# A change to a kernel

A Trainium2 kernel in raw Bass. Each change is traced through the code before it is run; then its result is given, and at the end why.

## The kernel

This version passes the check below. Parts that the changes do not touch are left out, as marked.

~~~python
import concourse.bass as bass
from concourse import mybir
from contextlib import ExitStack
def gated_block(nc, x, token_ids, ctx_w, g_xattn, g_ffn, gate_w, gate_b, val_w, val_b, out_w, out_b, out):
    f32, f16, bf16 = mybir.dt.float32, mybir.dt.float16, mybir.dt.bfloat16
    i32, u32 = mybir.dt.int32, mybir.dt.uint32
    ALU, ACT, AX = mybir.AluOpType, mybir.ActivationFunctionType, mybir.AxisListType
    P = 128
    B, S, D = x.shape
    N = B * S
    E = ctx_w.shape[0]
    H = gate_w.shape[0]
    KD = D // P
    TILES = N // P
    UNITS = TILES + E - 1
    COLS = N // P
    PER_EXPERT = 25000 // E
    HC = H // D
    G = H // P
    EPS = 1e-5
    MAGIC = 12582912.0
    H_SCALE, W_SCALE, GU_SCALE = 64.0, 256.0, 4.0
    QMAX = 127.0
    CEIL = MAGIC * P
    OFF = 2 * N
    XG, XT = 5, 4
    MEAN, RSTD, TOKEN, ROW = D, D + 1, D + 2, D + 3
    EARLY = 2
    BEFORE_EARLY = UNITS - 3
    W_SLOT = 8
    GAMMA_SLOT = (4, 8, 12)
    PAIRS = 3 * G // 2
# ... lines 33 to 35 left out
    x1_rows = nc.dram_tensor("x1_rows", (N, ROW), f32, kind="Internal").ap()
    ctx = ExitStack()
    with ctx:
        def sb(name, shape, dt):
            return ctx.enter_context(nc.sbuf_tensor(name, shape, dt))
        def sem(name):
            return ctx.enter_context(nc.semaphore(name))
        raw = sb("raw", [P, 3 * G, D], f32)
        raw_flat = raw[:, :, :].rearrange("p g d -> p (g d)")
        tern = sb("tern", [P, 3 * G, D], bf16)
        w_hi = sb("w_hi", [P, E * KD, D], f16)
        w_lo = sb("w_lo", [P, E * KD, D], f16)
# ... lines 48 to 51 left out
        hT_hi, hT_lo, guT_hi, guT_lo = (turned[:, i, :] for i in range(4))
# ... lines 53 to 64 left out
        mean_var = sb("mean_var", [P, 2], f32)
        rstd = sb("rstd", [P, 1], f32)
        bn6 = sb("bn6", [P, 2, 6], f32)
        halves = sb("halves", [P, 2], f32)
        magic = sb("magic", [P, 2], f32)
        gates = sb("gates", [P, 2], f32)
        tanh_g = sb("tanh_g", [P, 2], f32)
        y_scale = sb("y_scale", [P, 1], f32)
        abs_sum = sb("abs_sum", [P, PAIRS], f32)
        gam = sb("gam", [P, 3], f32)
        inv_gam = sb("inv_gam", [P, 3], f32)
        out_gam = sb("out_gam", [P, 1], f32)
        gam_sum = sb("gam_sum", [P, 3], f32)
        var_eps = sb("var_eps", [P, 2], f32)
        one = sb("one", [P, 1], f32)
        route = x1_sb[:, 0, :]
        ge = route[:, 0:3 * COLS].rearrange("p (k c) -> p k c", k=3)
        tokf = route[:, 48:64]
        ceiled = route[:, 64:68]
        raised = route[:, 68:72]
        base = route[:, 72:76]
        place = route[:, 80:144].rearrange("p (c e) -> p c e", e=E)
        place_m = route[:, 144:208].rearrange("p (c e) -> p c e", e=E)
        slot_f = route[:, 208:224]
        unit_a = route[:, 224:240]
        unit_f = route[:, 240:256]
        row_f = route[:, 256:272]
        absent = route[:, 272:272 + UNITS]
        padding = route[:, 76:80]
        shift = route[:, 300:300 + 3 * UNITS].rearrange("p (k u) -> p k u", k=3)
        place_of = route[:, 360:360 + UNITS]
# ... lines 96 to 104 left out
        def area(n, dt=f32):
            v = raw_flat[:, at[0]:at[0] + n]
            at[0] += n
            return v if dt == f32 else v.bitcast(dt)
# ... lines 109 to 121 left out
        row_at = area(XT)
        assert at[0] <= G * D * 2
        z = area(2 * H).rearrange("p (b d) -> p b d", b=2)
        z_frees = -(-at[0] // (2 * D))
        y_out = area(2 * D).rearrange("p (b d) -> p b d", b=2)
        assert at[0] <= 3 * G * D
        bank = [ctx.enter_context(nc.psum_tensor(f"bank{i}", [P, D], f32)) for i in range(8)]
        hT_ps, a_ps, guT_ps, y_ps = bank[0:4]
        wT_ps = [bank[4][:, :].bitcast(bf16), bank[5][:, :].bitcast(bf16)]
        small = bank[6]
        prefix_ps = small[:, 0:(COLS + 1) * E]
        perm_ps = small[:, 128:128 + UNITS]
        gam_ps = bank[7]
        ctx_order = (1, 2, 3, 4, 5, 7, 0, 1, 2, 3, 4, 5, 7, 2, 3, 4)
        ctx_bank = [bank[n] for n in ctx_order]
        g_ps, v_ps = bank[0:2], bank[2:4]
        ziT_ps = wT_ps
        xiT_ps = bank[6][:, :].bitcast(bf16)[:, 0:D]
        o_ps = bank[7]
        tok_loaded, gates_loaded = sem("tok_loaded"), sem("gates_loaded")
        ctx_loaded = [sem(f"ctx_loaded{e}") for e in range(E)]
        raw_loaded = [sem(f"raw_loaded{n}") for n in range(12)]
        consts_made, consts32, consts16 = sem("consts_made"), sem("consts32"), sem("consts16")
        mask_made, prefix_done, hot_made, perm_done = sem("mask_made"), sem("prefix_done"), sem("hot_made"), sem("perm_done")
        route_step, gather_ready, scatter_ready, experts_ready = (
            sem("route_step"), sem("gather_ready"), sem("scatter_ready"), sem("experts_ready"))
        row_loaded, named = [sem(f"row_loaded{n}") for n in range(XT)], sem("named")
        unit_hot_made, silu_first = sem("unit_hot_made"), sem("silu_first")
        ctxT_done, whi_made, wlo_made = sem("ctxT_done"), sem("whi_made"), sem("wlo_made")
        tanh_made, yscale_made = sem("tanh_made"), sem("yscale_made")
        gathered = [sem(f"gathered{n}") for n in range(XG)]
        scattered = [sem(f"scattered{n}") for n in range(2)]
        rstd_made = sem("rstd_made")
        unit_bn, unit_aggr, x1_bn, x1_stats, eps_added, x1_ready = (
            sem("unit_bn"), sem("unit_aggr"), sem("x1_bn"), sem("x1_stats"), sem("eps_added"), sem("x1_ready"))
        h_made, hT_done, hThi_made, hTlo_made = sem("h_made"), sem("hT_done"), sem("hThi_made"), sem("hTlo_made")
        a_done, silu_made, gu_made = sem("a_done"), sem("silu_made"), sem("gu_made")
        guT_done, guThi_made, guTlo_made = sem("guT_done"), sem("guThi_made"), sem("guTlo_made")
        y_done, x1_made = sem("y_done"), sem("x1_made")
        abs_summed, gam_done, gam_step, gam_made = sem("abs_summed"), sem("gam_done"), sem("gam_step"), sem("gam_made")
        rounded, signed, wT_done, wT_kept = sem("rounded"), sem("signed"), sem("wT_done"), sem("wT_kept")
        bias_loaded = sem("bias_loaded")
        x1_loaded = [sem(f"x1_loaded{n}") for n in range(XT)]
        xn_made, x_step, xs_made, xq_made, xi_made, xiT_done, xiT_kept = (
            sem("xn_made"), sem("x_step"), sem("xs_made"), sem("xq_made"), sem("xi_made"), sem("xiT_done"), sem("xiT_kept"))
        g_done, v_done, g_made, v_made, s_made, z_made = (
            sem("g_done"), sem("v_done"), sem("g_made"), sem("v_made"), sem("s_made"), sem("z_made"))
        zmax_made, z_step, zs_made, zq_made, zi_made, ziT_done, ziT_kept = (
            sem("zmax_made"), sem("z_step"), sem("zs_made"), *([sem(f"{name}{half}") for half in range(2)] for name in (
                "zq_made", "zi_made", "ziT_done", "ziT_kept")))
        xs2_made, zs2_made, outgam_made = sem("xs2_made"), sem("zs2_made"), sem("outgam_made")
        o_done, o_made, biased, stored = sem("o_done"), sem("o_made"), sem("biased"), [sem("stored0"), sem("stored1")]
        block = ctx.enter_context(nc.Block())
        def flat(ap):
            return ap.rearrange("p a b -> p (a b)")
        @block.sync
        def _(sp):
            sp.dma_start(tok[:, :], tok_v).then_inc(tok_loaded, 16)
            for e in range(E):
                sp.dma_start(raw[:, 2 * G + KD * e:2 * G + KD * (e + 1), :],
                             ctx_w[e, :, :].rearrange("(c p) d -> p c d", p=P)).then_inc(ctx_loaded[e], 16)
            sp.dma_start(gates[:, 0:1], g_xattn.partition_broadcast(P)).then_inc(gates_loaded, 16)
            sp.dma_start(gates[:, 1:2], g_ffn.partition_broadcast(P)).then_inc(gates_loaded, 16)
            for q in range(XG):
                sp.wait_ge(gathered[q], 16)
            for n in range(12):
                if n >= XG:
                    sp.wait_ge(gathered[n % XG], 16 * (n // XG + 1))
                m, q = n // 4, n % 4
                if m < 2:
                    w = (gate_w, val_w)[m]
                    rows = w[q * 4 * P:(q + 1) * 4 * P, :].rearrange("(g p) d -> p g d", p=P)
                    sp.dma_start(raw[:, m * G + 4 * q:m * G + 4 * q + 4, :], rows).then_inc(raw_loaded[n], 16)
                else:
                    if q == 0:
                        sp.wait_ge(ctxT_done, E * KD)
                    for k in range(KD):
                        cols = out_w[k * P:(k + 1) * P, q * 4 * P:(q + 1) * 4 * P].rearrange("p (g m) -> p g m", m=P)
                        sp.dma_start(raw[:, 2 * G + 4 * q:2 * G + 4 * q + 4, k * P:(k + 1) * P], cols).then_inc(raw_loaded[n], 16)
# ... lines 201 to 204 left out
            def stored_units(count):
                for n in range(2):
                    sp.wait_ge(scattered[n], 16 * ((count + 1 - n) // 2))
            def load_rows(t, n):
                sp.dma_start(x1_in[:, n, :], x1_rows[bass.ds(t * P, P), :]).then_inc(x1_loaded[n], 16)
            def load_tokens(t, n):
                sp.dma_start(row_at[:, n:n + 1], x1_rows[bass.ds(t * P, P), TOKEN:ROW],
                             allow_slow_non_contiguous=True).then_inc(row_loaded[n], 16)
            stored_units(BEFORE_EARLY)
            for t in range(EARLY):
# ... lines 215 to 230 left out
        def _(pool):
            nc.gpsimd.memset(one[:, :], 1.0).then_inc(consts32, 1)
            nc.gpsimd.memset(mask[:, COLS, :], 0.0).then_inc(consts16, 1)
            nc.gpsimd.memset(ones16[:, :], 1.0).then_inc(consts16, 1)
            nc.gpsimd.memset(before16[:, :], 1.0).then_inc(consts_made, 1)
            pool.wait_ge(consts_made, 1)
            nc.gpsimd.affine_select(out=before16[:, :], in_=before16[:, :], compare_op=ALU.is_gt, fill=0.0,
                                    base=0, pattern=[[1, P]], channel_multiplier=-1).then_inc(consts16, 1)
            nc.gpsimd.memset(ident32[:, :], 0.0).then_inc(consts_made, 1)
            pool.wait_ge(consts_made, 2)
            nc.gpsimd.affine_select(out=ident32[:, :], in_=ident32[:, :], compare_op=ALU.not_equal, fill=1.0,
                                    base=0, pattern=[[-1, P]], channel_multiplier=1).then_inc(consts_made, 1)
            for ap, pattern, first, step in ((iota_unit, [[P, UNITS]], 0, 0), (iota_id, [[1, COLS]], 1, COLS),
                                             (iota_place, [[P, UNITS]], 0, 1), (iota_col, [[1, P]], 0, 0)):
                nc.gpsimd.iota(ap, pattern=pattern, base=first, channel_multiplier=step,
                               allow_small_or_imprecise_dtypes=True).then_inc(consts32, 1)
            for ap, value in ((halves[:, 0:1], -0.5), (halves[:, 1:2], EPS),
                              (magic[:, 0:1], MAGIC), (magic[:, 1:2], -MAGIC), (ones32[:, :], 1.0)):
                nc.gpsimd.memset(ap, value).then_inc(consts32, 1)
            pool.wait_ge(consts_made, 3)
            nc.gpsimd.tensor_copy(ident16[:, :], ident32[:, :]).then_inc(consts16, 1)
            def gather(j):
                if j >= XG:
                    pool.wait_ge(x1_made, j - XG + 1)
                nc.gpsimd.indirect_dma_start(
                    out=xg[:, j % XG, :], out_offset=None, in_=x_rows,
                    in_offset=bass.IndirectOffsetOnAxis(ap=gather_at[:, j:j + 1], axis=0)).then_inc(gathered[j % XG], 16)
            def scatter(j):
                if j == 0:
                    pool.wait_ge(scatter_ready, 1)
                if j == BEFORE_EARLY:
                    for t in range(EARLY):
                        pool.wait_ge(x1_loaded[t], 16)
                        pool.wait_ge(row_loaded[t], 16)
                pool.wait_ge(named, j + 1)
                pool.wait_ge(x1_ready, j + 1)
                nc.gpsimd.indirect_dma_start(
                    out=x1_rows, out_offset=bass.IndirectOffsetOnAxis(ap=scatter_at[:, j:j + 1], axis=0),
# ... lines 269 to 271 left out
            def rstd_of(var, to, kind, stats, n, made):
                pool.wait_ge(stats, n + 1)
                if n:
                    pool.wait_ge(made, n)
                eps = var_eps[:, kind:kind + 1]
                nc.gpsimd.tensor_tensor(eps, var, halves[:, 1:2], ALU.add).then_inc(eps_added, 1)
                eps_adds[0] += 1
                pool.wait_ge(eps_added, eps_adds[0])
                nc.gpsimd.tensor_tensor(to, eps, halves[:, 0:1], ALU.pow).then_inc(made, 1)
            def unit_rstd(j):
                rstd_of(mean_var[:, 1:2], rstd[:, :], 0, unit_aggr, j, rstd_made)
            def x1_rstd(j):
                column = x1_sb[:, j % 2, RSTD:RSTD + 1]
                rstd_of(column, column, 1, x1_stats, j, x1_ready)
                nc.gpsimd.tensor_copy(x1_sb[:, j % 2, TOKEN:ROW].bitcast(u32), gather_at[:, j:j + 1]).then_inc(named, 1)
            def round_pair(p):
                m = p // (G // 2)
                if p % (G // 2) == 0:
                    pool.wait_ge(gam_made, m + 1)
                    for q in range(4):
                        pool.wait_ge(raw_loaded[4 * m + q], 16 if m < 2 else 16 * KD)
                w = flat(raw[:, 2 * p:2 * p + 2, :])
                nc.gpsimd.tensor_scalar(w, w, inv_gam[:, m:m + 1], magic[:, 0:1], ALU.mult, ALU.add).then_inc(rounded, 1)
            pool.wait_ge(consts32, 10)
            pool.wait_ge(gather_ready, 1)
            for j in range(XG):
                gather(j)
            for j in range(2):
                unit_rstd(j)
            for j in range(UNITS + 2):
                if j + 2 < UNITS:
                    unit_rstd(j + 2)
                if j >= 2:
                    x1_rstd(j - 2)
                    scatter(j - 2)
                if XG <= j + XG - 1 < UNITS:
                    gather(j + XG - 1)
                if W_SLOT <= j + 1 < W_SLOT + PAIRS // 2:
                    round_pair(2 * (j + 1 - W_SLOT))
                    round_pair(2 * (j + 1 - W_SLOT) + 1)
            def zi_free(u):
                for half in range(2):
                    pool.wait_ge(ziT_done[half], u)
            def unshift_z(u, half):
                pool.wait_ge(consts32, 10)
                pool.wait_ge(zq_made[half], u)
                a, b = half * H // 2, (half + 1) * H // 2
                nc.gpsimd.tensor_scalar(zi[:, a:b], zq[:, a:b], magic[:, 1:2], one[:, 0:1],
                                        ALU.add, ALU.mult).then_inc(zi_made[half], 1)
            def z_chunk(t, c):
                pool.wait_ge(s_made, HC * t + c + 1)
                pool.wait_ge(v_made, HC * t + c + 1)
                nc.gpsimd.tensor_tensor(flat(z[:, bass.ds(t % 2, 1), c * D:(c + 1) * D]), s_post[:, c % 2, :],
                                        v_pre[:, c % 2, :], ALU.mult).then_inc(z_made, 1)
            def add_bias(t):
                pool.wait_ge(xn_made, t + 1)
                v = flat(x1_in[:, bass.ds(t % XT, 1), 0:D])
                nc.gpsimd.tensor_tensor(v, v, bias_o, ALU.add).then_inc(biased, 1)
            def store(former, n):
                pool.wait_ge(consts32, 10)
                pool.wait_ge(o_made, former)
                nc.gpsimd.indirect_dma_start(
                    out=out_rows, out_offset=bass.IndirectOffsetOnAxis(ap=row_at[:, n:n + 1].bitcast(u32), axis=0),
                    in_=y_out[:, n % 2, :], in_offset=None).then_inc(stored[n % 2], 16)
            def slot(t, n, before=True, before2=True, after=True, unit=True, last=False):
                dynamic = not isinstance(t, int)
                t = pool.snap(t) if dynamic else t
                former = pool.snap(t - 1) if dynamic else t - 1
                if unit:
                    z_chunk(t, 0)
                if after and before:
                    add_bias(t + 1)
                if unit:
                    z_chunk(t, 1)
                if before2:
                    zi_free(former)
                if unit:
                    z_chunk(t, 2)
                if before:
                    unshift_z(t, 0)
                if unit and not last:
                    z_chunk(t, 3)
                if before and not last:
                    unshift_z(t, 1)
                if before2:
                    store(former, (n - 2) % XT)
            pool.wait_ge(signed, z_frees)
            slot(0, 0, before=False, before2=False)
            pool.wait_ge(z_step, 1)
            add_bias(0)
            add_bias(1)
# ... lines 363 to 365 left out
            with pool.Fori(1, TILES // XT - 1) as r:
                for n in range(XT):
                    slot(r * XT + n, n)
            for n in range(XT):
                slot(TILES - XT + n, n, after=(n < XT - 1), last=(n == XT - 1))
            store(TILES - 1, XT - 2)
            store(TILES, XT - 1)
        @block.tensor
        def _(pe):
            pe.wait_ge(consts16, 3)
            pe.wait_ge(mask_made, 1)
            mask_flat = flat(mask[:, :, :])
            nc.tensor.matmul(prefix_ps, before16[:, :], mask_flat, start=True, stop=False)
            for s in range(1, COLS + 1):
                last = nc.tensor.matmul(prefix_ps[:, s * E:], ones16[:, :], mask_flat[:, 0:(COLS + 1 - s) * E],
                                        start=False, stop=(s == COLS))
            last.then_inc(prefix_done, 1)
            def ctx_group(n):
                e, kd = n // KD, n % KD
                if n == 0:
                    pe.wait_ge(consts_made, 3)
                if kd == 0:
                    pe.wait_ge(ctx_loaded[e], 16)
                if ctx_order[n] in ctx_order[:n]:
                    former = max(i for i in range(n) if ctx_order[i] == ctx_order[n])
                    pe.wait_ge(wlo_made, former + 1)
                for c in range(KD):
                    last = nc.tensor.transpose(ctx_bank[n][:, c * P:(c + 1) * P],
                                               raw[:, 2 * G + KD * e + c, kd * P:(kd + 1) * P], ident32[:, :])
                last.then_inc(ctxT_done, 1)
            for n in range(4):
                ctx_group(n)
            pe.wait_ge(unit_hot_made, 1)
            for c in range(COLS):
                pe.wait_ge(hot_made, c + 1)
                last = nc.tensor.matmul(perm_ps, row_hot[:, c, :], unit_hot[:, 1, c, :],
                                        start=(c == 0), stop=(c == COLS - 1))
            last.then_inc(perm_done, 1)
            for n in range(4, E * KD - 2):
                ctx_group(n)
            def turn_h(j):
                pe.wait_ge(h_made, j + 1)
                for k in range(KD):
                    last = nc.tensor.transpose(hT_ps[:, k * P:(k + 1) * P], h_sb[:, k * P:(k + 1) * P], ident32[:, :])
                last.then_inc(hT_done, 1)
            def expert_of(j):
                return pe.value_load(expert_row[0:1, bass.ds(j, 1)], min_val=0, max_val=(E - 1) * KD)
            def product(acc, hi, lo, e4, wlo=None, between=None):
                for i, (a, w) in enumerate(((hi, w_hi), (lo, w_hi), (hi, w_lo))):
                    if i == 2 and wlo is not None:
                        pe.wait_ge(wlo_made, wlo)
                    if i == 1 and between is not None:
                        between()
                    for k in range(KD):
                        last = nc.tensor.matmul(acc[:, :], a[:, k * P:(k + 1) * P], flat(w[:, bass.ds(e4 + k, 1), :]),
                                                start=(k == 0 and i == 0), stop=(k == KD - 1 and i == 2))
                return last
            def turn_gu(j):
                pe.wait_ge(gu_made, j + 1)
                for k in range(KD):
                    last = nc.tensor.transpose(guT_ps[:, k * P:(k + 1) * P], gu_sb[:, k * P:(k + 1) * P], ident32[:, :])
                last.then_inc(guT_done, 1)
            def turn_pair(p, b, first=False):
                pe.wait_ge(signed, p + 1)
                if not first:
                    pe.wait_ge(wT_kept, p - 1)
                for i in range(2):
                    for k in range(KD):
                        c = i * D + k * P
                        last = nc.tensor.transpose(wT_ps[b][:, c:c + P], sign_sb[:, b, c:c + P], ident16[:, :])
                last.then_inc(wT_done, 1)
            def slot(j, before=True, unit=True, after=True, pairs=False, first_pairs=False, wlo=None):
                if before:
                    turn_gu(j - 1)
                if unit:
                    e4 = expert_of(j)
                    pe.wait_ge(hTlo_made, j + 1)
                    product(a_ps, hT_hi, hT_lo, e4, wlo).then_inc(a_done, 1)
                if after:
                    turn_h(j + 1)
                if pairs:
                    for b in range(2):
                        turn_pair(2 * (j - W_SLOT - 1) + b, b, first_pairs)
                if before:
                    e4 = expert_of(j - 1)
                    pe.wait_ge(guTlo_made, j)
                    if not (isinstance(j, int) and j == 1):
                        pe.wait_ge(x1_made, j - 1)
                    product(y_ps, guT_hi, guT_lo, e4).then_inc(y_done, 1)
            def sum_gamma(m):
                pe.wait_ge(abs_summed, G // 2 * (m + 1))
                pe.wait_ge(consts32, 10)
                if m:
                    pe.wait_ge(gam_made, m)
                of = slice(G // 2 * m, G // 2 * (m + 1))
                nc.tensor.matmul(gam_ps[:, of], ones32[:, :], abs_sum[:, of], start=True, stop=True).then_inc(gam_done, 1)
            pe.wait_ge(wlo_made, 7)
            turn_h(0)
            for n in range(E * KD - 2, E * KD):
                ctx_group(n)
            pe.wait_ge(whi_made, E * KD)
            pe.wait_ge(wlo_made, 8)
            pe.wait_ge(experts_ready, 1)
            slot(0, before=False, wlo=E * KD)
            for j in range(1, W_SLOT + 1):
                slot(j)
                if j in GAMMA_SLOT:
                    sum_gamma(GAMMA_SLOT.index(j))
            slot(W_SLOT + 1, pairs=True, first_pairs=True)
            with pe.Fori(W_SLOT + 2, GAMMA_SLOT[2] + 1) as j:
                slot(j, pairs=True)
            sum_gamma(2)
            with pe.Fori(GAMMA_SLOT[2] + 1, UNITS - 1) as j:
                slot(j, pairs=True)
            slot(UNITS - 1, after=False, pairs=True)
            def turn_x(t):
                pe.wait_ge(xi_made, t + 1)
                for k in range(KD):
                    last = nc.tensor.transpose(xiT_ps[:, k * P:(k + 1) * P], xi[:, k * P:(k + 1) * P], ident16[:, :])
                last.then_inc(xiT_done, 1)
            def gate_val(t, c, start=False, only=(0, 1)):
                n = HC * t + c
                for m in only:
                    ps, made, done = ((g_ps, g_made, g_done), (v_ps, v_made, v_done))[m]
                    if not (start and c < 2):
                        pe.wait_ge(made, n - 1)
                    for k in range(KD):
                        rhs = tern[:, m * G + c * KD:m * G + (c + 1) * KD, k * P:(k + 1) * P]
                        last = nc.tensor.matmul(ps[c % 2][:, :].rearrange("p (a b) -> p a b", b=P),
                                                flat(xiT[:, bass.ds(t % 2, 1), k * P:(k + 1) * P]), rhs, start=(k == 0), stop=(k == KD - 1))
                    last.then_inc(done, 1)
            def turn_z(t, half):
                pe.wait_ge(zi_made[half], t + 1)
                for k in range(G // 2):
                    c = half * H // 2 + k * P
                    last = nc.tensor.transpose(ziT_ps[half][:, k * P:(k + 1) * P], zi[:, c:c + P], ident16[:, :])
                last.then_inc(ziT_done[half], 1)
            def down(t, half, start=False):
                pe.wait_ge(ziT_kept[half], t + 1)
                if half == 0 and start:
                    pe.wait_ge(wT_kept, PAIRS)
                elif half == 0:
                    pe.wait_ge(o_made, t)
                for k in range(half * G // 2, (half + 1) * G // 2):
                    last = nc.tensor.matmul(o_ps[:, :], ziT[:, k, :], tern[:, 2 * G + k, :],
                                            start=(k == 0), stop=(k == G - 1))
                if half == 1:
                    last.then_inc(o_done, 1)
            def ffn_slot(t, unit=True, before=True, after=True, start=False, start_down=False):
                if unit:
                    pe.wait_ge(xiT_kept, t + 1)
# ... lines 517 to 537 left out
            pe.wait_ge(x1_made, UNITS - 1)
            product(y_ps, guT_hi, guT_lo, e4, between=lambda: turn_x(0)).then_inc(y_done, 1)
            pe.wait_ge(xiT_kept, 1)
            pe.wait_ge(wT_kept, G)
# ... lines 542 to 554 left out
            gate_val(1, 3)
            ffn_slot(2, start_down=True)
            with pe.Fori(3, TILES - 1) as t:
                ffn_slot(t)
            ffn_slot(TILES - 1, after=False)
            for t in (TILES - 2, TILES - 1):
                if t == TILES - 2:
                    turn_z(t, 0)
                    down(t, 0)
                    turn_z(t, 1)
                else:
                    turn_z(t, 0)
                    turn_z(t, 1)
                    down(t, 0)
                down(t, 1)
        @block.scalar
        def _(act):
            act.wait_ge(consts32, 1)
            nc.scalar.activation(tanh_g[:, 0:1], one[:, :], ACT.Silu).then_inc(silu_first, 1)
            def w_high(n):
                act.wait_ge(ctxT_done, n + 1)
                nc.scalar.activation(w_hi[:, n, :], ctx_bank[n][:, :], ACT.Copy, scale=W_SCALE).then_inc(whi_made, 1)
            for n in range(E * KD - 2):
                w_high(n)
            def h_hi(j):
                act.wait_ge(hT_done, j + 1)
                nc.scalar.activation(hT_hi, hT_ps[:, :], ACT.Copy, scale=H_SCALE).then_inc(hThi_made, 1)
            def silu(j):
                act.wait_ge(a_done, j + 1)
                nc.scalar.activation(gu_sb[:, :], a_ps[:, :], ACT.Silu, scale=1 / (H_SCALE * W_SCALE)).then_inc(silu_made, 1)
            def gu_hi(j):
                act.wait_ge(guT_done, j + 1)
                nc.scalar.activation(guT_hi, guT_ps[:, :], ACT.Copy, scale=GU_SCALE).then_inc(guThi_made, 1)
            def sum_abs(p):
                act.wait_ge(raw_loaded[p // 2], 16 if p < G else 16 * KD)
                if p:
                    act.wait_ge(abs_summed, p)
                nc.scalar.activation(flat(tern[:, 2 * p:2 * p + 2, :]), flat(raw[:, 2 * p:2 * p + 2, :]), ACT.Abs,
                                     accum_out=abs_sum[:, p:p + 1]).then_inc(abs_summed, 1)
            def sign_pair(p, b, first=False):
                act.wait_ge(rounded, p + 1)
                if not first:
                    act.wait_ge(wT_done, p - 1)
                nc.scalar.activation(sign_sb[:, b, :], flat(raw[:, bass.ds(2 * p, 2), :]), ACT.Sign,
                                     bias=magic[:, 1:2]).then_inc(signed, 1)
            h_hi(0)
            for n in range(E * KD - 2, E * KD):
                w_high(n)
            act.wait_ge(gates_loaded, 32)
            act.wait_ge(silu_first, 1)
            nc.scalar.activation(tanh_g[:, :], gates[:, :], ACT.Tanh).then_inc(tanh_made, 1)
            def slot(j, before=True, unit=True, after=True, sums=False, pairs=False, first_pairs=False):
                if before:
                    gu_hi(j - 1)
                if sums:
                    sum_abs(2 * j)
                    sum_abs(2 * j + 1)
                if unit:
                    silu(j)
                if after:
                    h_hi(j + 1)
                if pairs:
                    for b in range(2):
                        sign_pair(2 * (j - W_SLOT) + b, b, first_pairs)
# ... lines 619 to 623 left out
            def x_round(t):
                act.wait_ge(xs_made, t + 1)
                nc.scalar.activation(xq, xn, ACT.Identity, scale=flat(sc[:, bass.ds(t, 1), 2:3]),
                                     bias=magic[:, 0:1]).then_inc(xq_made, 1)
            def x_unshift(t, start=False):
                act.wait_ge(xq_made, t + 1)
                if not start:
                    act.wait_ge(xiT_done, t)
                nc.scalar.activation(xi, xq, ACT.Identity, bias=magic[:, 1:2]).then_inc(xi_made, 1)
            def x_keep(t):
                act.wait_ge(xiT_done, t + 1)
                nc.scalar.activation(flat(xiT[:, bass.ds(t % 2, 1), :]), xiT_ps, ACT.Copy).then_inc(xiT_kept, 1)
            def z_round(t, half, start=False):
                act.wait_ge(zs_made, t + 1)
                if not start:
                    act.wait_ge(zi_made[half], t)
                a, b = half * H // 2, (half + 1) * H // 2
                nc.scalar.activation(zq[:, a:b], flat(z[:, bass.ds(t % 2, 1), a:b]), ACT.Identity,
                                     scale=flat(sc[:, bass.ds(t, 1), 12:13]), bias=magic[:, 0:1]).then_inc(zq_made[half], 1)
            def silu_gate(t, c, start=False):
                n = HC * t + c
                act.wait_ge(g_made, n + 1)
                if not (start and c < 2):
                    act.wait_ge(z_made, n - 1)
                nc.scalar.activation(s_post[:, c % 2, :], g_pre[:, c % 2, :], ACT.Silu).then_inc(s_made, 1)
            def z_keep(t, half):
                act.wait_ge(ziT_done[half], t + 1)
                nc.scalar.activation(flat(ziT[:, half * G // 2:(half + 1) * G // 2, :]), ziT_ps[half], ACT.Copy).then_inc(ziT_kept[half], 1)
            def ffn_slot(t, unit=True, before=True, before2=True, after=True, start=False, start_z=False):
                if start_z:
                    x_round(2)
# ... lines 655 to 694 left out
        def _(dve):
            steps = [0]
            def then(ins):
                steps[0] += 1
                ins.then_inc(route_step, 1)
                dve.wait_ge(route_step, steps[0])
# ... lines 701 to 724 left out
            for c in range(COLS):
                v.tensor_scalar(row_hot[:, c, :], iota_col, row_f[:, c:c + 1], None, ALU.is_equal).then_inc(hot_made, 1)
                if c == 0:
                    then(v.tensor_tensor(unit_hot[:, 0, :, :], iota_unit.unsqueeze(1).broadcast_to([P, COLS, UNITS]),
# ... lines 729 to 734 left out
            for k in range(2, E):
                then(v.scalar_tensor_tensor(exp_f[:, k - 1, :], iota_unit, base[:, k:k + 1],
                                            exp_f[:, k - 2, :], ALU.is_ge, ALU.add))
            v.tensor_scalar(expert_row[:, :], exp_f[0:1, E - 2, :], float(KD), None, ALU.mult).then_inc(experts_ready, 1)
            def w_low(n):
                dve.wait_ge(whi_made, n + 1)
                v.scalar_tensor_tensor(w_lo[:, n, :], ctx_bank[n][:, :], W_SCALE, w_hi[:, n, :],
                                       ALU.mult, ALU.subtract).then_inc(wlo_made, 1)
            def unit_rows(j):
                return flat(xg[:, bass.ds(j % XG, 1), :])
            def norm(j):
                dve.wait_ge(rstd_made, j + 1)
                v.tensor_scalar(h_sb[:, :], unit_rows(j), mean_var[:, 0:1], rstd[:, 0:1],
                                ALU.subtract, ALU.mult).then_inc(h_made, 1)
            def unit_stats(j):
                dve.wait_ge(gathered[j % XG], j // XG * 16 + 16)
                v.bn_stats(bn6[:, 0, :], unit_rows(j)).then_inc(unit_bn, 1)
                dve.wait_ge(unit_bn, j + 1)
                if j:
                    dve.wait_ge(h_made, j)
                v.bn_aggr(mean_var[:, :], bn6[:, 0, :]).then_inc(unit_aggr, 1)
            def h_low(j):
                dve.wait_ge(hThi_made, j + 1)
                v.scalar_tensor_tensor(hT_lo, hT_ps[:, :], H_SCALE, hT_hi, ALU.mult, ALU.subtract).then_inc(hTlo_made, 1)
            def gu(j):
                dve.wait_ge(silu_made, j + 1)
                v.scalar_tensor_tensor(gu_sb[:, :], a_ps[:, :], 1 / (H_SCALE * W_SCALE), gu_sb[:, :],
                                       ALU.mult, ALU.mult).then_inc(gu_made, 1)
            def gu_low(j):
                dve.wait_ge(guThi_made, j + 1)
                v.scalar_tensor_tensor(guT_lo, guT_ps[:, :], GU_SCALE, guT_hi, ALU.mult, ALU.subtract).then_inc(guTlo_made, 1)
            def x1(j):
                dve.wait_ge(y_done, j + 1)
                if j == 0:
                    dve.wait_ge(scatter_ready, 1)
                if j >= 2:
                    dve.wait_ge(scattered[j % 2], 16 * (j // 2))
                v.scalar_tensor_tensor(x1_sb[:, j % 2, 0:D], y_ps[:, :], y_scale[:, 0:1], xg[:, j % XG, :],
                                       ALU.mult, ALU.add).then_inc(x1_made, 1)
            def x1_bn_stats(j):
                dve.wait_ge(x1_made, j + 1)
                v.bn_stats(bn6[:, 1, :], x1_sb[:, j % 2, 0:D]).then_inc(x1_bn, 1)
            def x1_aggr(j):
                dve.wait_ge(x1_bn, j + 1)
                v.bn_aggr(x1_sb[:, j % 2, MEAN:MEAN + 2], bn6[:, 1, :]).then_inc(x1_stats, 1)
            def keep_pair(p, b):
                dve.wait_ge(wT_done, p + 1)
                v.tensor_copy(flat(tern[:, 2 * p:2 * p + 2, :]), wT_ps[b]).then_inc(wT_kept, 1)
            def gamma(m):
                dve.wait_ge(gam_done, m + 1)
                v.tensor_reduce(gam_sum[:, m:m + 1], gam_ps[:, G // 2 * m:G // 2 * (m + 1)], AX.X, ALU.add).then_inc(gam_step, 1)
                dve.wait_ge(gam_step, 2 * m + 1)
                v.tensor_scalar(gam[:, m:m + 1], gam_sum[:, m:m + 1], 1 / (H * D), 1e-5, ALU.mult, ALU.max).then_inc(gam_step, 1)
                dve.wait_ge(gam_step, 2 * m + 2)
                v.reciprocal(inv_gam[:, m:m + 1], gam[:, m:m + 1]).then_inc(gam_made, 1)
            def padding_before():
                then(v.tensor_tensor(padding, ceiled, prefix_ps[:, COLS * E:(COLS + 1) * E], ALU.subtract))
                for k in range(1, E):
                    v.tensor_scalar(shift[:, k - 1, :], iota_unit, base[:, k:k + 1], padding[:, k - 1:k], ALU.is_ge, ALU.mult)
                then(v.tensor_scalar(absent, perm_ps, 0.5, float(OFF), ALU.is_lt, ALU.mult))
                then(v.tensor_tensor(place_of, iota_place, absent, ALU.add))
            def scatter_places():
                for k in range(1, E - 1):
                    then(v.tensor_tensor(place_of, place_of, shift[:, k - 1, :], ALU.subtract))
                v.tensor_tensor(scatter_at[:, :], place_of, shift[:, E - 2, :], ALU.subtract).then_inc(scatter_ready, 1)
            for n in range(6):
                w_low(n)
            unit_stats(0)
            w_low(6)
            norm(0)
            for n in range(7, 11):
                w_low(n)
            h_low(0)
            for n in range(11, E * KD):
                w_low(n)
            unit_stats(1)
            norm(1)
            dve.wait_ge(tanh_made, 1)
            v.tensor_scalar(y_scale[:, :], tanh_g[:, 0:1], 1 / (GU_SCALE * W_SCALE), None, ALU.mult).then_inc(yscale_made, 1)
            dve.wait_ge(yscale_made, 1)
            for j in range(UNITS):
                if j >= 1:
                    gu_low(j - 1)
                if j >= 2:
                    x1_aggr(j - 2)
                if j == 0:
                    unit_stats(2)
                    padding_before()
                gu(j)
# ... lines 824 to 827 left out
                if 2 < j + 2 < UNITS:
                    unit_stats(j + 2)
                if 0 <= j - W_SLOT - 1 < PAIRS // 2:
                    for b in range(2):
                        keep_pair(2 * (j - W_SLOT - 1) + b, b)
# ... lines 833 to 841 left out
            def col(t, k, w=1):
                return flat(sc[:, bass.ds(t, 1), k:k + w])
            def tile_rows(t):
                return flat(x1_in[:, bass.ds(t % XT, 1), 0:D])
            def tile_norm(t, start=False):
                if not start:
                    dve.wait_ge(xq_made, t)
                of = bass.ds(t % XT, 1)
                v.tensor_scalar(xn, tile_rows(t), flat(x1_in[:, of, MEAN:MEAN + 1]), flat(x1_in[:, of, RSTD:RSTD + 1]),
                                ALU.subtract, ALU.mult).then_inc(xn_made, 1)
            def x_max(t):
                dve.wait_ge(xn_made, t + 1)
                v.tensor_reduce(col(t, 0), xn, AX.X, ALU.max, apply_absolute_value=True).then_inc(x_step, 1)
            def x_gamma(t):
                dve.wait_ge(x_step, 2 * t + 1)
                v.tensor_scalar(col(t, 1), col(t, 0), 1e-5, 1 / QMAX, ALU.max, ALU.mult).then_inc(x_step, 1)
            def x_scales(t):
                dve.wait_ge(x_step, 2 * t + 2)
                v.reciprocal(col(t, 2), col(t, 1)).then_inc(xs_made, 1)
                v.tensor_scalar(col(t, 3, 2), gam[:, 0:2], col(t, 1), None, ALU.mult).then_inc(xs2_made, 1)
            def pre_gate(t, c, start=False):
                n = HC * t + c
                if c == 0:
                    dve.wait_ge(xs2_made, t + 1)
                dve.wait_ge(g_done, n + 1)
                if not (start and c < 2):
                    dve.wait_ge(s_made, n - 1)
                v.scalar_tensor_tensor(g_pre[:, c % 2, :], g_ps[c % 2][:, :], col(t, 3), bias_g[:, c * D:(c + 1) * D],
                                       ALU.mult, ALU.add).then_inc(g_made, 1)
            def pre_val(t, c, start=False):
                n = HC * t + c
                dve.wait_ge(v_done, n + 1)
                if not (start and c < 2):
                    dve.wait_ge(z_made, n - 1)
                v.scalar_tensor_tensor(v_pre[:, c % 2, :], v_ps[c % 2][:, :], col(t, 4), bias_v[:, c * D:(c + 1) * D],
                                       ALU.mult, ALU.add).then_inc(v_made, 1)
            def z_max(t, c):
                dve.wait_ge(z_made, HC * t + c + 1)
                v.tensor_reduce(col(t, 5 + c), flat(z[:, bass.ds(t % 2, 1), c * D:(c + 1) * D]), AX.X, ALU.max,
                                apply_absolute_value=True).then_inc(zmax_made, 1)
            def z_max_all(t):
                dve.wait_ge(zmax_made, HC * t + HC)
                v.tensor_reduce(col(t, 9), col(t, 5, 4), AX.X, ALU.max).then_inc(z_step, 1)
            def z_gamma(t):
                dve.wait_ge(z_step, 2 * t + 2)
                v.tensor_scalar(col(t, 11), col(t, 9), 1e-5, 1 / QMAX, ALU.max, ALU.mult).then_inc(z_step, 1)
            def z_scales(t):
                dve.wait_ge(z_step, 2 * t + 3)
                v.reciprocal(col(t, 12), col(t, 11)).then_inc(zs_made, 1)
                v.tensor_tensor(col(t, 13), col(t, 11), out_gam[:, 0:1], ALU.mult).then_inc(zs2_made, 1)
            def finish(t, n, tokens):
                dve.wait_ge(o_done, t + 1)
                dve.wait_ge(biased, t + 1)
                dve.wait_ge(zs2_made, t + 1)
                dve.wait_ge(row_loaded[n], tokens)
                v.scalar_tensor_tensor(flat(y_out[:, bass.ds(t % 2, 1), :]), o_ps[:, :], col(t, 13), tile_rows(t),
                                       ALU.mult, ALU.add).then_inc(o_made, 1)
# ... lines 899 to 911 left out
            dve.wait_ge(bias_loaded, 48)
            v.tensor_scalar(bias_o, bias_o, tanh_g[:, 1:2], None, ALU.mult).then_inc(z_step, 1)
            v.tensor_tensor(out_gam[:, :], gam[:, 2:3], tanh_g[:, 1:2], ALU.mult).then_inc(outgam_made, 1)
            x1_aggr(UNITS - 2)
# ... lines 916 to 920 left out
            def unshift_z(u, half):
                dve.wait_ge(zq_made[half], u)
                dve.wait_ge(ziT_done[half], u - 1)
                a, b = half * H // 2, (half + 1) * H // 2
                v.tensor_scalar(zi[:, a:b], zq[:, a:b], -MAGIC, None, ALU.add).then_inc(zi_made[half], 1)
            def ffn_slot(r, n, before=True, after=True, start=False, last=False):
                t = r * XT + n
                pre_gate(t, 0, start)
# ... lines 929 to 1001 left out
_INS = ["x", "itok_BxS_13_99985", "ctx_2048", "g_xattn", "g_ffn", "L0_ffn_gate_w", "L0_ffn_gate_b",
        "L0_ffn_val_w", "L0_ffn_val_b", "L0_ffn_out_w", "L0_ffn_out_b"]
def kernel(**inputs):
# ... lines 1005 to 1009 left out
    for name in _INS:
        a = np.ascontiguousarray(inputs[name])
        arrays[f"in_{name}"] = a
        args.append(nc.dram_tensor(f"in_{name}", a.shape, mybir.dt.from_np(a.dtype), kind="ExternalInput").ap())
    out = nc.dram_tensor("out_0", inputs["x"].shape, mybir.dt.float32, kind="ExternalOutput").ap()
# ... lines 1015 to 1017 left out
~~~

## The check

Each version is built for the chip and then run in the instruction-level simulator with its race detector on. The run must end, and the outputs must be finite and agree with the reference within bounds. A version can fail by a data race, a semaphore race, a deadlock, NaN or inf, wrong values, a read of memory that it has not written, or a refusal by the build. The simulator fills memory that was never written with NaN and refuses most reads of bytes that still belong to an earlier tile. The race detector takes semaphore waits and drains, with what follows from them, as order. Queue order serves between TensorE's matmuls and transposes, except in the row-tile case below; on another engine it does not order a compute instruction's write after an earlier compute instruction's read, whatever the distance. It also counts as data races, when nothing orders them, two engines on one PSUM bank and 32-partition quadrant, reads included; two matmuls from different row tiles of one tiling mode into one bank and quadrant; and two Pool instructions in which different Q7 cores both read or both write the same 16 partitions, the cores being counted from each operand's start partition. A wait on an engine's compute instruction covers its earlier compute instructions. Most reads of SBUF or PSUM bytes last written under another tensor's name are refused, padding included.

## Change 1, to the kernel above

~~~diff
--- before.py
+++ after.py
@@ -77,6 +77,8 @@
         gam_sum = sb("gam_sum", [P, 3], f32)
         var_eps = sb("var_eps", [P, 2], f32)
         one = sb("one", [P, 1], f32)
+        def flat_pair(buffer, p):
+            return buffer[:, 2 * p:2 * p + 2, :].rearrange("p a b -> p (a b)").bitcast(f32)
         route = x1_sb[:, 0, :]
         ge = route[:, 0:3 * COLS].rearrange("p (k c) -> p k c", k=3)
         tokf = route[:, 48:64]
@@ -134,6 +136,8 @@
         gam_ps = bank[7]
         ctx_order = (1, 2, 3, 4, 5, 7, 0, 1, 2, 3, 4, 5, 7, 2, 3, 4)
         ctx_bank = [bank[n] for n in ctx_order]
+        pool_groups = (9, 11, 13, 15)
+        w_full = {n: flat_pair(tern, i) for i, n in enumerate(pool_groups)}
         g_ps, v_ps = bank[0:2], bank[2:4]
         ziT_ps = wT_ps
         xiT_ps = bank[6][:, :].bitcast(bf16)[:, 0:D]
@@ -146,6 +150,7 @@
         route_step, gather_ready, scatter_ready, experts_ready = (
             sem("route_step"), sem("gather_ready"), sem("scatter_ready"), sem("experts_ready"))
         row_loaded, named = [sem(f"row_loaded{n}") for n in range(XT)], sem("named")
+        w_full_made, wlo_pool = sem("w_full_made"), sem("wlo_pool")
         unit_hot_made, silu_first = sem("unit_hot_made"), sem("silu_first")
         ctxT_done, whi_made, wlo_made = sem("ctxT_done"), sem("whi_made"), sem("wlo_made")
         tanh_made, yscale_made = sem("tanh_made"), sem("yscale_made")
@@ -171,6 +176,11 @@
                 "zq_made", "zi_made", "ziT_done", "ziT_kept")))
         xs2_made, zs2_made, outgam_made = sem("xs2_made"), sem("zs2_made"), sem("outgam_made")
         o_done, o_made, biased, stored = sem("o_done"), sem("o_made"), sem("biased"), [sem("stored0"), sem("stored1")]
+        def group_read(engine, n):
+            if n in pool_groups:
+                engine.wait_ge(w_full_made, pool_groups.index(n) + 1)
+            else:
+                engine.wait_ge(wlo_made, n + 1 - sum(g < n for g in pool_groups))
         block = ctx.enter_context(nc.Block())
         def flat(ap):
             return ap.rearrange("p a b -> p (a b)")
@@ -296,8 +306,12 @@
             pool.wait_ge(gather_ready, 1)
             for j in range(XG):
                 gather(j)
-            for j in range(2):
-                unit_rstd(j)
+            unit_rstd(0)
+            for i, n in enumerate(pool_groups):
+                pool.wait_ge(w_full_made, i + 1)
+                pool.wait_ge(whi_made, n + 1)
+                nc.gpsimd.tensor_tensor(w_lo[:, n, :], w_full[n], w_hi[:, n, :], ALU.subtract).then_inc(wlo_pool, 1)
+            unit_rstd(1)
             for j in range(UNITS + 2):
                 if j + 2 < UNITS:
                     unit_rstd(j + 2)
@@ -388,7 +402,7 @@
                     pe.wait_ge(ctx_loaded[e], 16)
                 if ctx_order[n] in ctx_order[:n]:
                     former = max(i for i in range(n) if ctx_order[i] == ctx_order[n])
-                    pe.wait_ge(wlo_made, former + 1)
+                    group_read(pe, former)
                 for c in range(KD):
                     last = nc.tensor.transpose(ctx_bank[n][:, c * P:(c + 1) * P],
                                                raw[:, 2 * G + KD * e + c, kd * P:(kd + 1) * P], ident32[:, :])
@@ -410,10 +424,11 @@
                 last.then_inc(hT_done, 1)
             def expert_of(j):
                 return pe.value_load(expert_row[0:1, bass.ds(j, 1)], min_val=0, max_val=(E - 1) * KD)
-            def product(acc, hi, lo, e4, wlo=None, between=None):
+            def product(acc, hi, lo, e4, low_parts=False, between=None):
                 for i, (a, w) in enumerate(((hi, w_hi), (lo, w_hi), (hi, w_lo))):
-                    if i == 2 and wlo is not None:
-                        pe.wait_ge(wlo_made, wlo)
+                    if i == 2 and low_parts:
+                        pe.wait_ge(wlo_made, E * KD - len(pool_groups))
+                        pe.wait_ge(wlo_pool, len(pool_groups))
                     if i == 1 and between is not None:
                         between()
                     for k in range(KD):
@@ -434,13 +449,13 @@
                         c = i * D + k * P
                         last = nc.tensor.transpose(wT_ps[b][:, c:c + P], sign_sb[:, b, c:c + P], ident16[:, :])
                 last.then_inc(wT_done, 1)
-            def slot(j, before=True, unit=True, after=True, pairs=False, first_pairs=False, wlo=None):
+            def slot(j, before=True, unit=True, after=True, pairs=False, first_pairs=False, low_parts=False):
                 if before:
                     turn_gu(j - 1)
                 if unit:
                     e4 = expert_of(j)
                     pe.wait_ge(hTlo_made, j + 1)
-                    product(a_ps, hT_hi, hT_lo, e4, wlo).then_inc(a_done, 1)
+                    product(a_ps, hT_hi, hT_lo, e4, low_parts).then_inc(a_done, 1)
                 if after:
                     turn_h(j + 1)
                 if pairs:
@@ -459,14 +474,14 @@
                     pe.wait_ge(gam_made, m)
                 of = slice(G // 2 * m, G // 2 * (m + 1))
                 nc.tensor.matmul(gam_ps[:, of], ones32[:, :], abs_sum[:, of], start=True, stop=True).then_inc(gam_done, 1)
-            pe.wait_ge(wlo_made, 7)
+            group_read(pe, 6)
             turn_h(0)
             for n in range(E * KD - 2, E * KD):
                 ctx_group(n)
             pe.wait_ge(whi_made, E * KD)
-            pe.wait_ge(wlo_made, 8)
+            group_read(pe, 7)
             pe.wait_ge(experts_ready, 1)
-            slot(0, before=False, wlo=E * KD)
+            slot(0, before=False, low_parts=True)
             for j in range(1, W_SLOT + 1):
                 slot(j)
                 if j in GAMMA_SLOT:
@@ -574,6 +589,8 @@
             def w_high(n):
                 act.wait_ge(ctxT_done, n + 1)
                 nc.scalar.activation(w_hi[:, n, :], ctx_bank[n][:, :], ACT.Copy, scale=W_SCALE).then_inc(whi_made, 1)
+                if n in pool_groups:
+                    nc.scalar.activation(w_full[n], ctx_bank[n][:, :], ACT.Copy, scale=W_SCALE).then_inc(w_full_made, 1)
             for n in range(E * KD - 2):
                 w_high(n)
             def h_hi(j):
@@ -585,6 +602,7 @@
             def gu_hi(j):
                 act.wait_ge(guT_done, j + 1)
                 nc.scalar.activation(guT_hi, guT_ps[:, :], ACT.Copy, scale=GU_SCALE).then_inc(guThi_made, 1)
+            act.wait_ge(wlo_pool, len(pool_groups))
             def sum_abs(p):
                 act.wait_ge(raw_loaded[p // 2], 16 if p < G else 16 * KD)
                 if p:
@@ -802,10 +820,10 @@
             unit_stats(0)
             w_low(6)
             norm(0)
-            for n in range(7, 11):
+            for n in (7, 8, 10):
                 w_low(n)
             h_low(0)
-            for n in range(11, E * KD):
+            for n in (12, 14):
                 w_low(n)
             unit_stats(1)
             norm(1)
~~~

### Trace

Step 1. The hunks in order.
- `flat_pair(buffer, p)`: a view of two rows of a bf16 buffer as f32.
- `pool_groups = (9, 11, 13, 15)`; `w_full[n]` is pair i of `tern`, i = 0..3.
- New semaphores `w_full_made` and `wlo_pool`.
- `group_read(engine, n)`: waits on `w_full_made` for pool groups, otherwise on a reduced `wlo_made` count.
- Pool: four subtractions into `w_lo[:, n, :]` between `unit_rstd(0)` and `unit_rstd(1)`.
- Tensor: `ctx_group` uses `group_read(pe, former)`.
- Tensor: `product` and `slot` take `low_parts`, which waits `wlo_made` 12 and `wlo_pool` 4.
- Tensor: `group_read(pe, 6)` and `group_read(pe, 7)` replace the counts 7 and 8.
- Scalar: `w_high(n)` gains a second activation into `w_full[n]` for pool groups.
- Scalar: `act.wait_ge(wlo_pool, len(pool_groups))` stands after `def gu_hi` and before `def sum_abs`.
- Vector: `w_low` runs for 7, 8, 10, then 12, 14.

Step 2. Sizes. `bank` is `[P, D]` f32 and one bank holds 2 KiB, and `ctx_order` has 16 entries. With `place` 64 columns over COLS and E, and the 2 KiB bank, D = 512, KD = 4, E = 4 fit, so E * KD = 16. Each `tern` pair is 2 * 512 bf16 = 2048 bytes = 512 f32, equal to the `ctx_bank[n]` row. The shapes of `w_full[n]`, `w_hi[:, n, :]` and `w_lo[:, n, :]` all give 512 elements. No SBUF is added.

Step 3. Is the Pool operation legal? Its operands are `w_full[n]` (f32), `w_hi` (f16) and `w_lo` (f16), all in SBUF. GpSimd cannot touch PSUM, and none of these is in PSUM. Each Q7 core works on its own 16 partitions, and all operands start at the same partition. The four outputs are disjoint slices. Nothing here is refused on the printed lines.

Step 4. Who writes `w_full[n]` before Pool reads it? The activation with `.then_inc(w_full_made, 1)`, through the same tensor `tern`. Pool's i-th trip waits `w_full_made` i + 1 and `whi_made` n + 1: (1, 10), (2, 12), (3, 14), (4, 16). Only Scalar increments `w_full_made`, in the order 9, 11, 13, 15, so every read that happens is ordered after its write.

Step 5. Do the new counts match Vector's order? Vector's order is 0..6, 7, 8, 10, 12, 14, twelve increments. `group_read(8)` gives 9, and group 8 is ninth. `group_read(10)` gives 11 - 1 = 10, and group 10 is tenth. The total of 12 equals `E * KD - len(pool_groups)`. The counts agree.

Step 6. Are PSUM banks reused safely? The formers are 7→0, 8→1, 9→2, 10→3, 11→4, 12→5, 13→8, 14→9, 15→10. For group 14 (bank 3) the former is 9: PE waits `w_full_made` 1, and Scalar's second read of that bank carries this increment, its first read being earlier on the same engine. Vector no longer reads bank 3 for group 9. For group 15 (bank 4) the former is 10, which is `wlo_made` 10, after Vector's read and, through `whi_made` 11, after Scalar's. No bank conflict appears.

Step 7. Now Scalar's queue, as the Python executes it. First comes `for n in range(E * KD - 2): w_high(n)`, n = 0..13. This yields `whi_made` = 14 and second activations for 9, 11, 13, so `w_full_made` = 3. The definitions of `h_hi`, `silu` and `gu_hi` emit nothing. The next emitted line is `act.wait_ge(wlo_pool, len(pool_groups))`, that is, `wlo_pool` >= 4. It is outside any `def`, at the indentation of the block body. Only after it come `h_hi(0)` and `for n in range(E * KD - 2, E * KD): w_high(n)` with n = 14, 15. Question: can `wlo_pool` reach 4 before `w_high(15)` is issued?

Step 8. Pool's queue. `unit_rstd(0)` needs `unit_aggr` 1, which Vector's `unit_stats(0)` gives after `w_low(5)`. Then group 9 needs `w_full_made` 1 and `whi_made` 10, both met; group 11 and group 13 likewise with 2, 12 and 3, 14. `wlo_pool` is now 3. The fourth trip executes `pool.wait_ge(w_full_made, 4)`. Its only source is `w_high(15)`, since 15 is in `pool_groups`, and that instruction stands behind Scalar's wait for `wlo_pool` 4. Pool waits on Scalar and Scalar waits on Pool. The increment of `wlo_pool` appears nowhere else.

Step 9. Can another engine break the cycle? PE transposes groups 0..13, then `group_read(pe, 6)` = `wlo_made` 7, then `turn_h(0)` on `h_made` 1. Vector gives both: `w_low(6)`, then `norm(0)` after `rstd_made` 1. PE then runs `ctx_group(14)` and `ctx_group(15)`, the latter after `wlo_made` 10, which `w_low(10)` supplies from `whi_made` 11. After that PE stops at `pe.wait_ge(whi_made, 16)` with the count at 14. Vector stops at `h_low(0)`, waiting `hThi_made` 1, which `h_hi(0)` would give behind the same Scalar wait. Neither increments `wlo_pool` or `w_full_made`, so the cycle stands on every schedule.

Step 10. Remaining places. Had the wait passed, it would guard `sum_abs`, whose output overwrites `tern` pairs 0..3 that Pool reads; the intent is clear, but the position comes before the last two `w_high` calls. `product` with `low_parts` waits on both semaphores before reading `w_lo` at i == 2, so that read is covered. Semaphore races: `wlo_pool` is incremented by Pool only, `w_full_made` by Scalar only. The omitted Scalar lines 619 to 623 come after the wait in queue order and cannot help.

Step 11. Ranking. Nothing before the stall is a race, a conflict or an illegal operand on the printed lines. The certain fault is the closed wait between `act.wait_ge(wlo_pool, 4)` and `pool.wait_ge(w_full_made, 4)`, with `wlo_pool` stuck at 3 and `w_full_made` stuck at 3. The forecast is a deadlock early in the kernel, before the first unit's product.

Verdict before the run: it deadlocks (chance of passing: 2 in 100).

### Result

The version deadlocked.

~~~text
DeadlockException: Deadlock detected!
simulate(): machine quiescent with 9 timeline(s) still parked — deadlock:
  Core 0: PL waits for ACT, ACT waits for PL.
  The program has branches, so an instruction said to be still to come may never run.
  Core 0: PL is stuck at I-254 (EventSemaphore, just before kernel.py:313): w_full_made (Sem134) is 3 and must be >= 4. ACT I-3562 (Activation, kernel.py:593) would add 1, but comes 4 instructions after I-3556, where ACT is stuck.
  Core 0: ACT is stuck at I-3556 (EventSemaphore, just before kernel.py:598): wlo_pool (Sem135) is 3 and must be >= 4. PL I-255 (TensorTensor, kernel.py:313) would add 1, but comes 1 instruction after I-254, where PL is stuck.
  Core 0: DVE is stuck at I-4067 (TensorScalarPtr, kernel.py:776): hThi_made (Sem159) is 0 and must be >= 1. ACT I-3557 (Activation, kernel.py:598) would add 1, but comes 1 instruction after I-3556, where ACT is stuck; 13 more instructions would add to it.
  Core 0: SP is stuck at I-70 (DMACopy, kernel.py:204): gathered0 (Sem143) is 16 and must be >= 32. PL I-274 (DMACopy, kernel.py:265) would add 16, but comes 12 instructions after I-254, where PL is stuck; 2 more instructions would add to it.
  Core 0: PE is stuck at I-1165 (EventSemaphore, just before kernel.py:426): whi_made (Sem139) is 14 and must be >= 16. ACT I-3559 (Activation, kernel.py:591) would 
~~~

## Trying a fix

Steps 7 and 8 found this: ACT I-3556 holds at `wlo_pool` 3 of 4, PL I-254 at `w_full_made` 3 of 4. The wait must follow `w_high(15)` yet precede every `sum_abs`; directly after the last `w_high` loop meets both.

~~~diff
--- before.py
+++ after.py
@@ -603,5 +603,4 @@
                 act.wait_ge(guT_done, j + 1)
                 nc.scalar.activation(guT_hi, guT_ps[:, :], ACT.Copy, scale=GU_SCALE).then_inc(guThi_made, 1)
-            act.wait_ge(wlo_pool, len(pool_groups))
             def sum_abs(p):
                 act.wait_ge(raw_loaded[p // 2], 16 if p < G else 16 * KD)
@@ -619,4 +618,5 @@
             for n in range(E * KD - 2, E * KD):
                 w_high(n)
+            act.wait_ge(wlo_pool, len(pool_groups))
             act.wait_ge(gates_loaded, 32)
             act.wait_ge(silu_first, 1)
~~~

Scalar now issues `h_hi(0)` and `w_high(15)` first, so `w_full_made` reaches 4, Pool's fourth subtraction follows and `wlo_pool` reaches 4. The wait still orders Pool's reads of `tern` before `sum_abs` overwrites them. No printed wait of Pool before that point needs a later Scalar instruction. The remaining risk is a left-out line that uses `tern` early or keeps an old `wlo_made` count; the printed counts agree, so a pass is likely. Chance of passing: 88 in 100.

The patched version passed the check.

The pass confirms that, with the wait behind `w_high(15)`, the handshake between Scalar and Pool completes and the outputs agree with the reference within bounds in the simulator; the patched version was not run on a chip. The patch cures the fault and keeps the whole change. It keeps one order that the change does not need: the `ACT.Tanh` activation still follows Pool's last subtraction. A wait inside `sum_abs` at `p == 0`, which was not run, would avoid that.

## Why change 1 failed

Each queue issues in order, so two engines that wait for each other lock when each wait's source stands behind the other wait; the code and the message give this rule. Before the change all of `w_low` ran on Vector, and no printed wait of Pool was on a semaphore that `w_high` raises. A chip would hang too: the Trainium skill's page "Debugging Trainium Hangs" lists unsatisfiable semaphore waits as a cause.

The trace in hindsight. Step 7 decided it by emitting Scalar's queue in Python order, and step 8 closed the cycle; both hold, as do step 9's stops for PE and DVE. Step 2 inferred D = 512 and E = 4 from printed slices, the length of `ctx_order` and the size of a bank, because the shapes themselves are not printed. The failing run never reached the fourth subtraction or the third part of the product with `low_parts`, so it does not settle those; the patched version runs both, with `w_full` in the same pairs of `tern`.

To carry over. When a change adds waits between engines, list each queue in emitted order and check that every increment a wait needs, up to the last trip, can be issued without passing that wait, on its own queue or through the waits of other engines. A wait placed between nested function definitions is issued there and then, not when the next function is called.
